# A change to a kernel

A Trainium2 kernel in raw Bass. Each change is traced through the code before it is run; then its result is given, and at the end why.

## The inputs

From the reference program:

~~~python
kernel_name = 'mk_decoder_preln_d1_seqx_r8_495d3c'
~~~

The reference program's inputs, by name, type and shape:

~~~text
x: float32 [4, 256, 256]
ctx_512: float32 [4, 256, 64]
L0_attn_Wqkv: float32 [768, 256]
L0_attn_Wout: float32 [256, 256]
L0_xattn_Wq: float32 [64, 64]
L0_xattn_Wk: float32 [64, 64]
L0_xattn_gamma_raw: float32 []
L0_ffn_gate_w: float32 [256, 64]
L0_ffn_bias: float32 [64]
L0_ffn_w_gate: float32 [64, 256, 96]
L0_ffn_w_up: float32 [64, 256, 96]
L0_ffn_w_down: float32 [64, 96, 256]
L0_ffn_ws_gate: float32 [256, 96]
L0_ffn_ws_up: float32 [256, 96]
L0_ffn_ws_down: float32 [96, 256]
~~~

## The kernel

This version passes the check below. Parts that the changes do not touch are left out, as marked.

~~~python
from contextlib import ExitStack
import numpy as np
import concourse.bass as bass
from concourse import mybir
F32 = mybir.dt.float32
BF16 = mybir.dt.bfloat16
I32 = mybir.dt.int32
ALU = mybir.AluOpType
ACT = mybir.ActivationFunctionType
AX = mybir.AxisListType.X
P = 128
B, S, E = 4, 256, 256
T = B * S
NT = T // P
TPB = S // P
# ... lines 16 to 19 left out
NE, KE, FF = 64, 6, 96
NG, KG = 8, 4
CAP = 2 * (2 * 128 * KE // NE)
CP = 64
SCALE = 2.5
NP = NE // 2
EPG = 8
PPG = EPG // 2
NSM = NE // EPG
GROUPS = ((0, 2), (2, 4), (4, 6), (6, 8))
NG2 = len(GROUPS)
RA = 8
RP = 22
ROW = 3 * E // 2
SLOTS = NE * CAP
FAR = 16384
NX = 4
# ... lines 37 to 43 stand in the diff
TERMS_K = (0, 1, 2, 0, 1, 0)
# ... lines 45 to 57 stand in the diff
AREAS = {"gen": [], "proj": [], "unit": [], "out": []}
USES = {"A1b": ("gen", "xnT"), "A1d": ("gen", "v"), "D1a": ("gen", "aT"), "D1d": ("gen", "onT"), "D1e": ("gen", "att"),
        "D3a": ("gen", "x3T"), "D3b": ("gen", "lg"), "X0": ("proj", "QT"), "X1": ("proj", "KT"), "A1c": ("proj", "qk"), "D1b": ("proj", "otok"),
        "P": ("gen", "pos")}
NORMS = []
for _st, _b in STEPS:
    if _st in USES:
        AREAS[USES[_st][0]].append((USES[_st][1], _b))
    NORMS += {"A1a": [("ln1", _b)], "D1e": [("ln2", _b)], "D2": [("ln3", _b)]}.get(_st, [])
    if _st == "X2":
        AREAS["unit"] += [("sim", 0), ("sim", 1)]
    if _st == "MT" and _b >= 1:
        AREAS["gen"] += [("mT", _b - 1)]
        AREAS["out"] += [(0, _b - 1), (1, _b - 1)]
# ... lines 72 to 80 stand in the diff
    return AREAS[area].index(name)
def decoder_kernel(nc, x, cosT, sinT, ctxT, wxT, wqkvT, woT, gamma, gate_w, bias, w_gu, w_dn, ws_gu, ws_dn, out):
    slot_dram = nc.dram_tensor("slot_rows", [SLOTS, ROW], F32, kind="Internal").ap()
    z_dram = nc.dram_tensor("expert_rows", [T * 8, E], F32, kind="Internal").ap()
    with ExitStack() as ctx:
# ... lines 86 to 89 left out
        def sem(name):
            return ctx.enter_context(nc.semaphore(name))
        res = sb("res", [P, NT, E])
        rows = sb("rows", [P, NT, ROW])
        x3 = rows[:, :, 0:E]
        meta = rows[:, :, E:ROW].rearrange("p t (e v) -> p t e v", v=2)
# ... lines 96 to 98 left out
        ring_dn = sb("ring_dn", [P, RA, 2, E])
        identf = sb("identf", [P, P])
        identb = sb("identb", [P, P], BF16)
        tri = sb("tri", [P, P], BF16)
        ones = sb("ones", [P, P], BF16)
# ... lines 104 to 114 left out
        gam = sb("gam", [P, 4])
# ... lines 116 to 124 left out
        def cut(phase, *shape, dt=F32):
            n = int(np.prod(shape))
            words = n if dt != BF16 else (n + 1) // 2
            a = arena[:, at[phase]:at[phase] + words]
            at[phase] += words
            if dt != F32:
                a = a.bitcast(dt)
            names = "abcde"[:len(shape)]
            if len(shape) > 1:
                a = a.rearrange(f"p ({' '.join(names)}) -> p {' '.join(names)}",
                                **{k: v for k, v in zip(names[1:], shape[1:])})
            return a
# ... lines 137 to 149 left out
        wo = cut(AT, 2, E)
# ... lines 151 to 162 left out
        otok = cut(AT, TPB, E)
        onT = cut(AT, 2, S)
        rec = cut(AT, TPB, H)
        mix = otok
        best = cut(AT, 2, 8)
        ctxs = prob[:, 0, :]
        wx = prob[:, 1, 0:2 * P].rearrange("p (a b) -> p a b", a=2)
# ... lines 170 to 176 stand in the diff
        hi2, lo2, ta2, tb2 = (cut(MO, NT * NG, 2) for _ in range(4))
        hi3, lo3, ta3, tb3 = (cut(MO, NT * NG, 1) for _ in range(4))
        gsum = cut(MO, NT, 12)
        gtop = cut(MO, NT, 8)
        gpick = cut(MO, NT, 8)
        gout = cut(MO, NT, 12)
        gpen = cut(MO, NT, NG)
        cand = cut(MO, NT, NE + 2)
        etop = cut(MO, NT, 8)
        epick = cut(MO, NT, 8)
        eout = cut(MO, NT, NE + 2)
        selb = cut(MO, 2 * NT - 1, NE, dt=BF16)
        wsel = cut(MO, NT, NE)
        wsum = cut(MO, NT)
        kept = cut(MO, NT, NE)
        goal = cut(MO, NT, NE)
        rank = cut(MO, NT, NE)
# ... lines 194 to 196 left out
        xg = arena[:, 0:NX * PPG * ROW].rearrange("p (x q w) -> p x q w", x=NX, q=PPG)
        at[MO] = NX * PPG * ROW + PPG * (ROW + 4)
# ... lines 199 to 211 left out
        zin = cut(MO, NZ, KE, E)
        fin = cut(MO, NZ, E)
        unit = pb("unit", [P, 2, 1024])
        proj = pb("proj", [P, 1024])
        gen = pb("gen", [P, 512])
        outp = pb("outp", [P, 512])
        genb = gen[:, :].bitcast(BF16)
        x_in = [sem(f"x_in{b}") for b in range(B)]
        ctx_in, gamma_in, rope_in, wqkv_in, wo_in, moe_in = (sem(n) for n in ("ctx_in", "gamma_in", "rope_in", "wqkv_in", "wo_in", "moe_in"))
        stack_in = [sem(f"stack_in{b}") for b in range(B)]
        blank_out = sem("blank_out")
        placed = [sem(f"placed{k}") for k in range(KE)]
        z_zeroed = sem("z_zeroed")
        ring_in = [sem(f"ring_in{i}") for i in range(RP)]
        slots_in = [sem(f"slots_in{i}") for i in range(NX)]
        scattered = [sem(f"scattered{i}") for i in range(NY)]
        z_in = [sem(f"z_in{i}") for i in range(NZ)]
        out_done = [sem(f"out_done{i}") for i in range(NZ)]
        dve_step, act_step, pool_step = sem("dve_step"), sem("act_step"), sem("pool_step")
        full = {a: sem(f"{a}_full") for a in AREAS}
        free = {"gen": sem("gen_free"), "proj": sem("proj_free"), "out": sem("out_free"),
# ... lines 233 to 252 stand in the diff
            n = nth(area, name)
            if area == "unit":
                eng.wait_ge(free["unit"][n % 2], n // 2 + 1)
            else:
                eng.wait_ge(free[area], n + 1)
        def unit_free(name):
            return free["unit"][nth("unit", name) % 2]
# ... lines 260 to 264 left out
                return ring[:, s].rearrange("p e c g f -> p e c (g f)")
            return ring2[:, s - RA, 0:8 * FF].rearrange("p (e c n) -> p e c n", e=2, c=2)
        def down_weights(p):
            s = p % RP
# ... lines 269 to 274 stand in the diff
            xv = x.rearrange("(t p) e -> p t e", p=P)
            sp.dma_start(ctxs[0:DC, :], ctxT).then_inc(ctx_in, 16)
            sp.dma_start(wx[0:DC, :, 0:DC], wxT.rearrange("a k n -> k a n")).then_inc(ctx_in, 16)
            sp.dma_start(res[:, 0:TPB, :], xv[:, 0:TPB, :]).then_inc(x_in[0], 16)
            sp.dma_start(wqkv, wqkvT.rearrange("(c p) n -> p c n", p=P)).then_inc(wqkv_in, 16)
            sp.dma_start(cosb, cosT).then_inc(rope_in, 16)
            sp.dma_start(sinb, sinT).then_inc(rope_in, 16)
            sp.dma_start(gam[:, 0:1], gamma.to_broadcast((P, 1))).then_inc(gamma_in, 16)
            for b in range(1, B):
                sp.dma_start(res[:, TPB * b:TPB * b + TPB, :], xv[:, TPB * b:TPB * b + TPB, :]).then_inc(x_in[b], 16)
            sp.dma_start(wo, woT.rearrange("(c p) n -> p c n", p=P)).then_inc(wo_in, 16)
            sp.dma_start(gatew[:, :, :], gate_w.rearrange("(c p) n -> p c n", p=P)).then_inc(moe_in, 16)
            sp.dma_start(wsgu[:, :, :], ws_gu.rearrange("(c p) n -> p c n", p=P)).then_inc(moe_in, 16)
            sp.dma_start(wsdn[:, :], ws_dn).then_inc(moe_in, 16)
            sp.dma_start(biasb[:, :], bias.to_broadcast((P, NE))).then_inc(moe_in, 16)
            def ring_fill(p):
                sp.dma_start(gate_up_weights(p).rearrange("p e c n -> p (e c n)"), w_gu[p]).then_inc(ring_in[p % RP], 16)
                sp.dma_start(down_weights(p)[0:FF].rearrange("p e n -> p (e n)"), w_dn[p]).then_inc(ring_in[p % RP], 16)
            def stack(b, j):
                sp.wait_ge((part0, part1, part2)[j], b + 1)
                for a, dst, terms in ((0, qst, TERMS_Q), (1, kst, TERMS_K)):
                    src = parts[b % 2][:, j, 2 * a:2 * a + 2, :].rearrange("p c s -> p (c s)")
                    for n, term in enumerate(terms):
                        if term == j:
                            to = dst[b % 3][n * D:(n + 1) * D].rearrange("p (g c) s -> p g (c s)", c=2)
                            sp.dma_start(to, src).then_inc(stack_in[b], 16)
            later = {("A2d", 1): range(0, 1), ("A2d", 2): range(1, RA - 6), ("D3a", 1): range(RA - 6, RA + 5), ("D3a", 3): range(RA + 5, RP)}
            for stage, b in STEPS:
                if stage == "A2d":
                    if b >= 3:
                        filled(sp, "unit", (T_UNITS[-1], b - 3))
                    for j in range(3):
                        stack(b, j)
                    if b == B - 1:
                        sp.wait_ge(zero_ready, 1)
                        sp.dma_start(slot_dram.rearrange("(a p) w -> p a w", p=P), blank[:, :].unsqueeze(1).broadcast_to((P, SLOTS // P, ROW))).then_inc(blank_out, 16)
                        zv = z_dram.rearrange("(t p k) n -> t p k n", p=P, k=8)
                        for t in range(NT):
                            sp.dma_start(zv[t, :, 0:KE, :], zero[:, :].unsqueeze(1).broadcast_to((P, KE, E))).then_inc(z_zeroed, 16)
                if (stage, b) == ("D3a", 1):
                    filled(sp, "unit", (T_UNITS[-1], 2))
                    sp.wait_ge(adj_row, B)
                if (stage, b) == ("D3a", B - 1):
                    filled(sp, "gen", ("att", B - 1))
                for p in later.get((stage, b), ()):
                    ring_fill(p)
            def slots(g):
# ... lines 322 to 330 stand in the diff
                slots(g)
            for p in range(NP):
                if p % PPG == PPG - 1 and p // PPG + NX < NSM:
                    slots(p // PPG + NX)
                if p + RP < NP:
                    sp.wait_ge(y_full, p + 1)
                    ring_fill(p + RP)
            for s in range(NY):
                sp.wait_ge(scattered[s], 16 * (NP // NY))
            zv = z_dram.rearrange("(t p k) n -> t p k n", p=P, k=8)
            ov = out.rearrange("(t p) e -> t p e", p=P)
            def rows_in(i):
                t, cols = PIECES[i]
                sp.dma_start(zin[:, i % NZ, :, cols], zv[t, :, 0:KE, cols]).then_inc(z_in[i % NZ], 16)
# ... lines 345 to 351 stand in the diff
            for s in range(NZ):
                sp.wait_ge(out_done[s], 16 * len(range(s, len(PIECES), NZ)))
        @block.tensor
        def _(pe):
            mm = nc.tensor.matmul
            def claim(area, name):
                n = nth(area, name)
                if area == "unit":
                    if n >= 2:
                        pe.wait_ge(free["unit"][n % 2], n // 2)
                elif n >= 1:
                    pe.wait_ge(free[area], n)
            def context_projection(m):
                claim("proj", ("QT", 0) if m == 0 else ("KT", 0))
# ... lines 366 to 368 left out
                for n in range(2):
                    last = mm(proj[:, n * 512:(n + 1) * 512], wx[:, m, :], ctxs[:, n * 512:(n + 1) * 512], start=True, stop=True)
                last.then_inc(full["proj"], 1)
            def similarity():
                emptied(pe, "proj", ("KT", 0))
# ... lines 374 to 387 left out
            def project_qk(b):
# ... lines 389 to 394 left out
                last.then_inc(full["proj"], 1)
# ... lines 396 to 401 left out
            def s_unit(b, key):
# ... lines 403 to 405 left out
                for j in range(1024 // n):
                    h = 1024 // n * u + j
                    area = unit_at((key, b))[:, j * n:(j + 1) * n]
# ... lines 409 to 411 left out
            def t_unit(b, key):
# ... lines 413 to 415 left out
                for j in range(1024 // w):
                    h = 1024 // w * u + j
                    area = unit_at((key, b))[:, j * w:(j + 1) * w]
# ... lines 419 to 447 left out
            def units(n):
                def step(b):
                    if n == 0 and b >= 1:
                        emptied(pe, "gen", ("mT", b - 1))
                    if n == 0 and b < B:
                        pe.wait_ge(stack_in[b], 16 * 2 * len(TERMS_Q))
                    if b >= 1:
                        t_unit(b - 1, T_UNITS[n])
                    if b < B:
                        s_unit(b, S_UNITS[n])
                    if b >= 1 and n >= 3:
                        pv(b - 1, n - 3)
                return step
# ... lines 461 to 470 left out
            def heads_by_token(b):
# ... lines 472 to 476 left out
                last.then_inc(full["proj"], 1)
# ... lines 478 to 499 left out
            def router(b):
# ... lines 501 to 508 left out
            def shared_in(n):
                claim("unit", ("sg", n))
                emptied(pe, "gen", ("x3T", 2 * n + 1))
                for g in range(2):
                    for c in range(2):
                        last = mm(unit_at(("sg", n))[0:FF, g * 512:(g + 1) * 512], wsgu[:, c, g * FF:(g + 1) * FF], x3T[:, c, n * 512:(n + 1) * 512], start=(c == 0), stop=(c == 1))
                last.then_inc(full["unit"], 1)
            def shared_out(n):
                area, to = (("unit", unit_at(("sd", 0))), ("proj", proj))[n]
                claim(area, ("sd", n))
                emptied(pe, "unit", ("sg", n))
                for j in range(4):
                    t = 4 * n + j
                    last = mm(to[:, j * E:(j + 1) * E], hsh[0:FF, t * P:(t + 1) * P], wsdn[:, :], start=True, stop=True)
                last.then_inc(full[area], 1)
            def positions(n):
                claim("gen", ("pos", n))
                pe.wait_ge(sel_ready, n + 1)
                pe.wait_ge(order_ready, 1)
                pe.wait_ge(pick_ready, 1)
                sf = selb.rearrange("p t e -> p (t e)")
                t0, t1 = GROUPS[n]
# ... lines 531 to 539 stand in the diff
                    pe.wait_ge(slots_in[g % NX], 32 * (g // NX + 1))
                if p >= 2:
                    pe.wait_ge(xt_free, p - 1)
                for c in range(2):
                    last = nc.tensor.transpose(unit[:, 0, (p % 2) * 512 + c * P:(p % 2) * 512 + (c + 1) * P], xg[:, g % NX, q, c * P:(c + 1) * P], identf[:, :])
                last.then_inc(xt_full, 1)
            def gate_up(p):
# ... lines 547 to 552 left out
                for c in range(2):
                    for e in range(2):
                        last = mm(unit[CP * e:CP * e + CP, 1, (p % 2) * 512:(p % 2) * 512 + 2 * FF], xgT[:, p % 2, c, CP * e:CP * (e + 1)],
                                  gate_up_weights(p)[:, e, c], start=(c == 0), stop=(c == 1), tile_position=(0, CP * e))
                last.then_inc(gu_full, 1)
            def hidden(p):
                pe.wait_ge(hid_ready, p + 1)
                if p >= 1:
                    pe.wait_ge(ht_free, p)
                nc.tensor.transpose(outp[0:FF, 0:P], hid[:, p % 2, :], identf[:, :]).then_inc(ht_full, 1)
            def down(p):
                pe.wait_ge(ht_free, p + 1)
                if p >= 2:
                    pe.wait_ge(y_free, p - 1)
                for e in range(2):
                    last = mm(proj[CP * e:CP * e + CP, (p % 2) * 512:(p % 2) * 512 + E], hidT[0:FF, p % 2, CP * e:CP * (e + 1)],
                              down_weights(p)[0:FF, e, :], start=True, stop=True, tile_position=(0, CP * e))
                last.then_inc(y_full, 1)
# ... lines 571 to 584 stand in the diff
            keep_clock(WARM)
            for p in range(NP + 3):
                if p < NP:
                    tokens_in(p)
                if 0 <= p - 1 < NP:
                    gate_up(p - 1)
                if 0 <= p - 3 < NP:
                    down(p - 3)
                if 0 <= p - 2 < NP:
# ... lines 594 to 599 stand in the diff
            act_fn = nc.scalar.activation
            def link(ins):
                steps[0] += 1
                ins.then_inc(act_step, 1)
                sc.wait_ge(act_step, steps[0])
            def copy_ctx(name, dst):
                filled(sc, "proj", (name, 0))
                nc.scalar.copy(dst, proj[:, :]).then_inc(free["proj"], 1)
            def similarity():
                sc.wait_ge(gamma_in, 16)
                act_fn(gam[:, 1:2], gam[:, 0:1], ACT.Sigmoid).then_inc(gamma_sig, 1)
                for u in range(2):
                    filled(sc, "unit", ("sim", u))
                    nc.scalar.copy(simS[:, 4 * u:4 * u + 4, :].rearrange("p t s -> p (t s)"), unit[:, u, :]).then_inc(sim_ready, 1)
                    act_fn(adj[:, 4 * u:4 * u + 4, :].rearrange("p t s -> p (t s)"), unit[:, u, :], ACT.Sigmoid,
                           scale=1.0 / (HC * (DC // HC) ** 0.5)).then_inc(free["unit"][u], 1)
            def spread(dst, src, kind, b):
                k = int(kind[2]) - 1
                sc.wait_ge(norm_ready, NORMS.index((kind, b)) + 1)
                for t in range(TPB):
                    ins = act_fn(dst[:, t, :], src[:, t, :], ACT.Identity, bias=shift[:, k, t:t + 1], scale=rstd[:, k, t:t + 1])
# ... lines 621 to 627 left out
            def mixing(b):
                if b == 0:
                    sc.wait_ge(gamma_ready, 1)
                sc.wait_ge(norm_ready, NORMS.index(("ln2", b)) + 1)
# ... lines 632 to 636 left out
            def norm_dims(b):
                filled(sc, "gen", ("xnT", b))
                nc.scalar.copy(xnT[:, b % 2].rearrange("p c s -> p (c s)"), gen[:, :]).then_inc(free["gen"], 1)
            def values(b):
                filled(sc, "gen", ("v", b))
                if b == 0:
                    sc.wait_ge(vaug_ready, 1)
                if b >= 3:
                    filled(sc, "out", (1, b - 3))
                nc.scalar.copy(vaug[:, b % 3, :, :, 0:D], gen[:, :].rearrange("p (t h d) -> p t h d", t=TPB, h=H)).then_inc(free["gen"], 1)
            def first_part(b):
                sc.wait_ge(roped, b + 1)
                if b >= 2:
                    sc.wait_ge(stack_in[b - 2], 16 * 2 * len(TERMS_Q))
                nc.scalar.copy(parts[b % 2][:, 0], qkc).then_inc(part0, 1)
            def second_part(b):
                sc.wait_ge(rest_ready, b + 1)
                nc.scalar.copy(parts[b % 2][:, 1], qkc).then_inc(part1, 1)
            def head_outputs(b, half):
                filled(sc, "out", (half, b))
                if b >= 1:
                    filled(sc, "proj", ("otok", b - 1))
                nc.scalar.copy(oT[:, 2 * half:2 * half + 2, :].rearrange("p g s -> p (g s)"), outp[:, :]).then_inc(free["out"], 1)
            def exponentials(n):
                def step(m):
                    if m == 0:
                        return
                    b = m - 1
                    key = T_UNITS[n]
                    filled(sc, "unit", (key, b))
                    if b == 0 and n == 0:
                        filled(sc, "unit", ("sim", 1))
                    if b >= 1 and n == 0:
                        filled(sc, "out", (1, b - 1))
                    act_fn(prob[:, n, :], unit_at((key, b)), ACT.Exp, scale=D ** -0.5).then_inc(unit_free((key, b)), 1)
                    if n == 5:
                        head_outputs(b, 0)
                return step
# ... lines 675 to 680 stand in the diff
            def x3_dims(b):
# ... lines 682 to 707 stand in the diff
                    sc.wait_ge(gu_full, q + 1)
                    if q >= 2:
                        sc.wait_ge(hid_ready, q - 1)
                    act_fn(act[:, q % 2, :], unit[:, 1, (q % 2) * 512:(q % 2) * 512 + FF], ACT.Silu).then_inc(act_ready, 1)
                if 0 <= p - 3 < NP:
                    q = p - 3
                    sc.wait_ge(y_full, q + 1)
                    if q >= NY:
# ... lines 716 to 721 stand in the diff
            def link(ins):
                steps[0] += 1
                ins.then_inc(pool_step, 1)
                gp.wait_ge(pool_step, steps[0])
            pool = nc.gpsimd
            link(pool.memset(cexp[:, 0:1], -0.5))
            link(pool.memset(identf[:, :], 0.0))
            pool.affine_select(out=identf[:, :], in_=identf[:, :], compare_op=ALU.not_equal, fill=1.0,
                               base=0, pattern=[[-1, P]], channel_multiplier=1).then_inc(ident_ready, 1)
            gp.wait_ge(ident_ready, 1)
            def inverse_root(kind, b):
                n = NORMS.index((kind, b))
# ... lines 734 to 738 left out
                link(pool.tensor_scalar(srs[:, :], mv[:, k, :, 1], EPS, None, ALU.add))
                link(pool.tensor_tensor(rstd[:, k, :], srs[:, :], cexp[:, 0:1].broadcast_to((P, TPB)), ALU.pow))
                if kind == "ln2":
                    link(pool.tensor_scalar(rstd[:, k, :], rstd[:, k, :], gam[:, 2:3], None, ALU.mult))
                    link(pool.tensor_scalar(grow[:, :], rstd[:, k, :], 1.0, None, ALU.add))
                pool.tensor_tensor(shift[:, k, :], nmean[:, :], rstd[:, k, :], ALU.mult).then_inc(norm_ready, 1)
                gp.wait_ge(norm_ready, n + 1)
            def constants():
# ... lines 747 to 750 left out
                link(pool.memset(masks, 0.0))
                link(pool.affine_select(out=masks, in_=masks, compare_op=ALU.is_ge, fill=NEG, base=0,
                                        pattern=[[-1, P]], channel_multiplier=1))
                link(pool.memset(masksT, 0.0))
                link(pool.affine_select(out=masksT, in_=masksT, compare_op=ALU.is_ge, fill=NEG, base=0,
                                        pattern=[[1, P]], channel_multiplier=-1))
                link(pool.memset(nmp, 0.0))
                link(pool.memset(sel, 0.0))
                for j in range(3):
                    end = pool.affine_select(out=sel, in_=sel, compare_op=ALU.not_equal, fill=1.0, base=-16 * j,
                                             pattern=[[-1, H], [0, P]], channel_multiplier=1)
                    if j < 2:
                        link(end)
                end.then_inc(const_ready, 1)
            def gamma_constants():
                gp.wait_ge(gamma_sig, 1)
                link(pool.tensor_scalar(gam[:, 2:3], gam[:, 1:2], -1.0, 1.0, ALU.mult, ALU.add))
                pool.tensor_scalar(gam[:, 3:4], gam[:, 1:2], 0.5, None, ALU.mult).then_inc(gamma_ready, 1)
                gp.wait_ge(gamma_ready, 1)
                link(pool.memset(blank[:, :], 0.0))
                pool.memset(blank[:, E:ROW].rearrange("p (e v) -> p e v", v=2)[:, :, 1], float(FAR)).then_inc(zero_ready, 1)
            def moe_constants():
# ... lines 773 to 779 stand in the diff
                pool.memset(keep[:, :, 0:1], 0.0).then_inc(order_ready, 1)
                gp.wait_ge(order_ready, 1)
            def times_sin(b):
                if b == 0:
                    return
                gp.wait_ge(shuffled, b)
                pool.tensor_tensor(qks, qks, sinb.unsqueeze(1).broadcast_to((P, 4, S)), ALU.mult).then_inc(sin_done, 1)
            def rope_sum(b):
                if b >= 1:
                    gp.wait_ge(sin_done, b + 1)
                    emptied(gp, "proj", ("qk", b))
# ... lines 791 to 803 left out
            def routing_constants(_):
                filled(gp, "gen", ("v", B - 1))
                gp.wait_ge(stack_in[B - 1], 16 * 2 * len(TERMS_Q))
# ... lines 807 to 815 left out
            def place_rows(n):
                if n and len(placements) == NT * KE:
                    gp.wait_ge(blank_out, 16)
                for _ in range(min(n, len(placements))):
                    t, k = placements.pop(0)
                    gp.wait_ge(place_ready, [t0 <= t < t1 for t0, t1 in GROUPS].index(True) + 1)
                    pool.indirect_dma_start(out=slot_dram, out_offset=bass.IndirectOffsetOnAxis(ap=place[:, t, k:k + 1], axis=0),
                                            in_=rows[:, t, :], in_offset=None, bounds_check=last_slot,
                                            oob_is_err=False).then_inc(placed[k], 16)
# ... lines 825 to 832 left out
            gp.wait_ge(x3_ready, B)
# ... lines 834 to 847 left out
        def _(ve):
# ... lines 849 to 856 left out
            def link(ins):
                need(mark(ins))
            def adjacency():
                rounds = (TOPA - 1) // 8
                col = (TOPA - 1) % 8
                for t in range(0, NT, 2):
# ... lines 863 to 876 left out
                    for i in range(2):
                        need(last[i])
                        ins = v.scalar_tensor_tensor(adj[:, t + i, :], simS[:, t + i, :], best[:, i, col:col + 1], adj[:, t + i, :], ALU.is_ge, ALU.mult)
# ... lines 880 to 892 left out
            def stats(kind, b, src):
                k = int(kind[2]) - 1
                if NORMS.index((kind, b)):
                    ve.wait_ge(var_ready, NORMS.index((kind, b)))
                ends = [mark(v.bn_stats(st6[:, t, :], src[:, t, :])) for t in range(TPB)]
                if kind == "ln1" and b:
                    ve.wait_ge(xn_ready, b)
                if kind == "ln3" and b:
                    ve.wait_ge(x3_ready, b)
                for t in range(TPB):
                    need(ends[t])
# ... lines 904 to 909 stand in the diff
            def rows_of(b):
                return res[:, TPB * b:TPB * b + TPB, :]
            def adj_of(b):
                return adj[:, TPB * b:TPB * b + TPB, :]
# ... lines 914 to 916 left out
            def rope_products(b):
                filled(ve, "proj", ("qk", b))
# ... lines 919 to 921 left out
                pv = proj[:, :].rearrange("p (m s) -> p m s", m=4)
                ins = v.stream_shuffle(qks.rearrange("p m s -> p (m s)"), proj[:, :], [i ^ HPC for i in range(32)])
# ... lines 924 to 927 left out
                v.tensor_tensor(qkc, pv, cosb.unsqueeze(1).broadcast_to((P, 4, S)), ALU.mult).then_inc(free["proj"], 1)
                if b == 0:
                    need(done)
                    v.tensor_tensor(qks, qks, sinb.unsqueeze(1).broadcast_to((P, 4, S)), ALU.mult).then_inc(sin_done, 1)
# ... lines 932 to 945 left out
            def shifts_turned(b):
                if b >= 1:
# ... lines 948 to 950 left out
                    v.tensor_copy(nmT, genb[:, 0:S]).then_inc(free["gen"], 1)
            def maxima(i):
                def step(b):
                    if b == B:
                        return
                    key = S_UNITS[i]
                    _, t, u = key
                    n = P * (t + 1)
                    c = 1024 // n
                    filled(ve, "unit", (key, b))
                    v.tensor_reduce(nmax[:, t, c * u:c * u + c], unit_at((key, b)).rearrange("p (h k) -> p h k", k=n), axis=AX,
                                    op=ALU.max, negate=True).then_inc(unit_free((key, b)), 1)
                return step
# ... lines 964 to 974 left out
            def add_transposed(b):
                filled(ve, "gen", ("aT", b))
                v.tensor_tensor(adj_of(b), adj_of(b), gen[:, :].rearrange("p (t e) -> p t e", t=TPB), ALU.add).then_inc(free["gen"], 1)
            def head_average(b):
# ... lines 979 to 981 left out
                if b >= 1:
                    filled(ve, "gen", ("onT", b - 1))
                v.tensor_tensor(otok.rearrange("p t (h d) -> p t h d", d=D), ov[:, :, :, 0:D],
                                rec.unsqueeze(3).broadcast_to((P, TPB, H, D)), ALU.mult).then_inc(free["proj"], 1)
            def attention_residual(b):
                filled(ve, "gen", ("att", b))
                v.tensor_tensor(rows_of(b), rows_of(b), gen[:, :].rearrange("p (t e) -> p t e", t=TPB), ALU.add).then_inc(free["gen"], 1)
                emptied(ve, "gen", ("att", b))
                stats("ln2", b, rows_of(b))
            def mixing(b):
                ve.wait_ge(norm_ready, NORMS.index(("ln2", b)) + 1)
                ve.wait_ge(spread_ready, b + 1)
                for t in range(TPB):
                    r = res[:, TPB * b + t, :]
# ... lines 996 to 998 left out
            def routing(n):
                t0, t1 = GROUPS[n]
                nt = t1 - t0
                ts = slice(t0, t1)
                gs = slice(t0 * NG, t1 * NG)
                if n == 0:
# ... lines 1005 to 1011 stand in the diff
                need(done)
                hi = mark(v.tensor_tensor(hi1[:, gs], g8[:, :, 0:4], g8[:, :, 4:8], ALU.max))
                yield
                lo = mark(v.tensor_tensor(lo1[:, gs], g8[:, :, 0:4], g8[:, :, 4:8], ALU.min))
# ... lines 1016 to 1066 left out
                v.tensor_scalar(chosen, eout[:, ts, 0:NE], -NEG / 10, None, ALU.is_ge).then_inc(sel_ready, 1)
                yield
                fl = lambda a: a.rearrange("p t e -> p (t e)")
                ve.wait_ge(sel_ready, n + 1)
# ... lines 1071 to 1090 left out
                v.tensor_tensor_scan(fl(rank[:, ts]), fl(keep[:, 0:nt, :]), fl(kept[:, ts]), 0.0, ALU.mult, ALU.add).then_inc(free["gen"], 1)
# ... lines 1092 to 1100 left out
                v.tensor_scalar(place[:, ts], top8[:, ts], -1.0, float(FAR), ALU.mult, ALU.add).then_inc(place_ready, 1)
# ... lines 1102 to 1104 left out
            def route_next(n):
# ... lines 1106 to 1109 left out
            def shared_hidden(n):
                ve.wait_ge(sh_act, n + 1)
                cols = slice(n * 512, (n + 1) * 512)
                v.tensor_tensor(hsh[0:FF, cols], ssh[0:FF, cols], unit_at(("sg", n))[0:FF, 512:1024], ALU.mult).then_inc(unit_free(("sg", n)), 1)
            def shared_add(n):
                area, of = (("unit", unit_at(("sd", 0))), ("proj", proj[:, :]))[n]
                filled(ve, area, ("sd", n))
                r = res[:, 4 * n:4 * n + 4, :].rearrange("p t e -> p (t e)")
                v.tensor_tensor(r, r, of, ALU.add).then_inc(free["proj"] if n else unit_free(("sd", 0)), 1)
            def slot_meta(g):
                ve.wait_ge(slots_in[g % NX], 32 * (g // NX + 1))
                if g == 0:
                    ve.wait_ge(moe_pads, 1)
                cols = slice(PPG * g, PPG * (g + 1))
                for e in range(2):
                    first = (g % NX) * PPG * ROW + E + 2 * (EPG * g + e)
                    some = arena[CP * e:CP * e + CAP, first:first + PPG * (ROW + 4)].rearrange("p (q w) -> p q w", q=PPG)
                    v.tensor_copy(wslot[CP * e:CP * e + CAP, cols], some[:, :, 0])
                    ins = v.tensor_copy(rowi[CP * e:CP * e + CAP, cols], some[:, :, 1])
                ins.then_inc(index_ready, 1)
# ... lines 1130 to 1136 stand in the diff
                if stage == "G":
                    route_some(b)
                if stage == "D1a":
                    while at_tile[0] < TPB * (b + 1):
                        fill(1)
                if stage in run:
# ... lines 1143 to 1148 stand in the diff
                if p < NP:
                    ve.wait_ge(xt_full, p + 1)
                    if p >= 2:
                        ve.wait_ge(gu_full, p - 1)
                    if p == 0:
                        ve.wait_ge(moe_pads, 1)
                    v.tensor_copy(xgT[:, p % 2].rearrange("p c (e s) -> p (c e) s", e=2)[:, :, 0:CAP],
                                  unit[:, 0, (p % 2) * 512:(p % 2) * 512 + E].rearrange("p (a s) -> p a s", a=4)[:, :, 0:CAP]).then_inc(xt_free, 1)
                if 0 <= p - 1 < NP:
# ... lines 1158 to 1162 left out
                if 0 <= p - 2 < NP:
                    q = p - 2
                    ve.wait_ge(ht_full, q + 1)
                    if q >= 2:
                        ve.wait_ge(y_full, q - 1)
                    v.tensor_copy(hidT[0:FF, q % 2, :], outp[0:FF, 0:P]).then_inc(ht_free, 1)
# ... lines 1169 to 1175 stand in the diff
                z = zin[:, i % NZ]
                half = mark(v.tensor_tensor(z[:, 0:3, cols], z[:, 0:3, cols], z[:, 3:6, cols], ALU.add))
                need(half)
                pair = mark(v.tensor_tensor(z[:, 0, cols], z[:, 0, cols], z[:, 1, cols], ALU.add))
                rest = mark(v.tensor_tensor(z[:, 2, cols], z[:, 2, cols], res[:, t, cols], ALU.add))
                need(rest)
                v.tensor_tensor(fin[:, i % NZ, cols], z[:, 0, cols], z[:, 2, cols], ALU.add).then_inc(fin_ready, 1)
# ... lines 1183 to 1224 left out
~~~

## The check

Each version is built for the chip and then run in the instruction-level simulator with its race detector on. The run must end, and the outputs must be finite and agree with the reference within bounds. A version can fail by a data race, a semaphore race, a deadlock, NaN or inf, wrong values, a read of memory that it has not written, or a refusal by the build. The simulator fills memory that was never written with NaN and refuses most reads of bytes that still belong to an earlier tile.

## Change 1, to the kernel above

~~~diff
--- before.py
+++ after.py
@@ -37,7 +37,9 @@
 NY = 8
 NZ = 8
 PIECES = [(t, slice(0, E)) for t in range(NT - 1)] + [(NT - 1, slice(0, E // 2)), (NT - 1, slice(E // 2, E))]
-WARM = 14
+BY_PE = (1, 4, 6)
+BY_DVE = tuple(i for i in range(len(PIECES)) if i not in BY_PE)
+WARM_IN, WARM, WARM_OUT = 10, 30, 18
 EPS = 1e-5
 NEG = -1e30
 TERMS_Q = (0, 0, 0, 1, 1, 2)
@@ -45,13 +47,7 @@
 KT = len(TERMS_Q) * D
 HPC = P // D
 STEPS = [(step[:-1] if step[0] not in "FGZ" else step[0], int(step[-1] if step[0] not in "FGZ" else step[1:])) for step in """
-    A1a0 X00 A1a1 A1b0 A1c0 A2a0 X10 A1d0 A2b0 A2c0 A1b1 A1c1 A2d0 X20 A2a1 MT0 A2b1 F27 U00 U10 A2c1 A2d1 A1a2 A1d1 U20
-    A1b2 F13 U30 U40 A1c2 A1d2 A2a2 U50 A2b2 F2 MS0 A1a3 ME0 MT1 F12 A2c2 U01 F8 A1b3 A2d2 U11 A1c3 A2a3 U21 F11 U31 F3
-    A2b3 U41 F2 A2c3 F1 U51 MS1 ME1 F1 MT2 A2d3 F9 U02 F7 A1d3 U12 D1b0 D1a0 D1c0 F5 U22 F1 D1d0 D1e0 F1 U32 U42 F1 D20
-    U52 ME2 MS2 MT3 F8 D3a0 F5 U03 F3 D1a1 F1 U13 D1b1 F1 D3b0 R0 V0 D1c1 U23 D1d1 G21 F7 G1 D1e1 U33 F4 D1a2 U43 G19
-    D21 U53 MS3 P0 MT4 F10 G99 D3a1 ME3 Z6 U04 Z2 D1b2 D3b1 F9 R1 F29 Z4 D1c2 F5 G2 F1 U14 F12 D1d2 G15 U24 F16 G3 D1e2
-    G17 U34 G2 F1 G99 F8 U44 P1 D22 U54 D1a3 ME4 F8 D1b3 F4 D3a2 F18 D1c3 F51 Sa0 G2 F10 Z2 D1d3 D3b2 F6 R2 G7 Z7 F8
-    D1e3 G18 Z4 F22 G8 F6 P2 G6 F1 MS4 D23 Z19 D3a3 F7 G99 F1 Z6 F16 D3b3 F11 R3 Sb0 F7 Z4 Sc0 F27 Z8 F99 Z1
+    A1a0 X00 A1a1 A1b0 A1c0 A2a0 X10 A1d0 A2b0 A2c0 A1b1 A1c1 A2d0 X20 A2a1 MT0 A2b1 F27 U00 U10 A2c1 A2d1 A1a2 A1d1 U20 A1b2 F13 U30 U40 A1c2 A1d2 A2a2 U50 A2b2 F2 MS0 A1a3 ME0 MT1 F12 A2c2 U01 F8 A1b3 A2d2 U11 A1c3 A2a3 U21 F11 U31 F3 A2b3 U41 F2 A2c3 F1 U51 MS1 ME1 F1 MT2 A2d3 F9 U02 F7 A1d3 U12 D1b0 D1a0 D1c0 F5 U22 F1 D1d0 D1e0 F1 U32 U42 F1 D20 U52 ME2 MS2 MT3 F8 D3a0 F5 U03 F3 D1a1 F1 U13 D1b1 F1 D3b0 R0 V0 D1c1 U23 D1d1 G21 F7 G1 D1e1 U33 F4 D1a2 U43 G19 D21 U53 MS3 P0 MT4 F10 G99 D3a1 ME3 Z6 U04 Z2 D1b2 D3b1 F9 R1 F29 Z4 D1c2 F5 G2 F1 U14 F12 D1d2 G15 U24 F16 G3 D1e2 G17 U34 G2 F1 G99 F8 U44 P1 D22 U54 D1a3 ME4 F8 D1b3 F4 D3a2 F18 D1c3 F51 G2 F10 Z2 D1d3 D3b2 F6 R2 G7 Z7 F8 D1e3 G18 Z4 F22 G8 F6 P2 G6 F1 MS4 D23 Z19 D3a3 F7 G99 F1 Z6 F16 D3b3 F11 R3 F7 Z4 F27 Z8 F99 Z1
 """.split()]
 S_UNITS = [("S", 0, 0), ("S", 0, 1), ("S", 1, 0), ("S", 1, 1), ("S", 1, 2), ("S", 1, 3)]
 T_UNITS = [("T", 1, 0), ("T", 0, 0), ("T", 0, 1), ("T", 1, 1), ("T", 0, 2), ("T", 0, 3)]
@@ -72,9 +68,7 @@
     if _st[0] == "U":
         _n = int(_st[1])
         AREAS["unit"] += [(T_UNITS[_n], _b - 1)] * (_b >= 1) + [(S_UNITS[_n], _b)] * (_b < B)
-    if _st in ("Sa", "Sc"):
-        AREAS["unit"] += [("sg" if _st == "Sa" else "sd", _b)]
-AREAS["unit"] += [(_n, _i) for _n, _i in (("sg", 0), ("sd", 0), ("sg", 1)) if (_n, _i) not in AREAS["unit"]]
+AREAS["unit"] += [("sg", 0), ("sg", 1), ("sd", 0)]
 AREAS["gen"] += [("pos", NG2 - 1)]
 AREAS["proj"] += [("sd", 1)]
 def nth(area, name):
@@ -170,7 +164,6 @@
         cq = prob[:, 2, :]
         ck = prob[:, 3, :]
         MO = "moe"
-        logit = cut(MO, NT, NE)
         score = cut(MO, NT, NE)
         sbias = cut(MO, NT, NE)
         hi1, lo1 = cut(MO, NT * NG, 4), cut(MO, NT * NG, 4)
@@ -233,20 +226,20 @@
                 "unit": [sem("unit_free0"), sem("unit_free1")]}
         ident_ready, pads_ready, const_ready, order_ready, pick_ready, moe_pads = (
             sem(n) for n in ("ident_ready", "pads_ready", "const_ready", "order_ready", "pick_ready", "moe_pads"))
-        zero_ready = sem("zero_ready")
+        zero_ready, ones_ready = sem("zero_ready"), sem("ones_ready")
         gamma_sig, gamma_ready, vaug_ready = sem("gamma_sig"), sem("gamma_ready"), sem("vaug_ready")
         var_ready, norm_ready, spread_ready = sem("var_ready"), sem("norm_ready"), sem("spread_ready")
         xn_ready, shuffled, sin_done, roped, part0, rest_ready, part1, part2 = (
             sem(n) for n in ("xn_ready", "shuffled", "sin_done", "roped", "part0", "rest_ready", "part1", "part2"))
         shift_ready, sim_ready, adj_row = (sem(n) for n in ("shift_ready", "sim_ready", "adj_row"))
         x3_ready = sem("x3_ready")
-        score_ready, sel_ready, place_ready = sem("score_ready"), sem("sel_ready"), sem("place_ready")
+        sel_ready, place_ready = sem("sel_ready"), sem("place_ready")
         sh_act = sem("sh_act")
         index_ready = sem("index_ready")
         xt_full, xt_free, gu_full, act_ready, hid_ready, ht_full, ht_free, y_full, y_free = (
             sem(n) for n in ("xt_full", "xt_free", "gu_full", "act_ready", "hid_ready", "ht_full", "ht_free",
                              "y_full", "y_free"))
-        fin_ready = sem("fin_ready")
+        fin_ready, sum_full, sum_free = sem("fin_ready"), sem("sum_full"), sem("sum_free")
         def filled(eng, area, name):
             eng.wait_ge(full[area], nth(area, name) + 1)
         def emptied(eng, area, name):
@@ -269,6 +262,9 @@
             return ring_dn[:, s] if s < RA else ring2[:, s - RA, 8 * FF:].rearrange("p (e n) -> p e n", e=2)
         def probs_at(key):
             return prob[:, T_UNITS.index(key), :]
+        def slot_half(eng, g, e):
+            src = slot_dram[(2 * g + e) * PPG * CAP:(2 * g + e + 1) * PPG * CAP].rearrange("(s q) w -> s (q w)", q=PPG)
+            eng.dma_start(xg[CP * e:CP * e + CAP, g % NX].rearrange("p q w -> p (q w)"), src).then_inc(slots_in[g % NX], 16)
         block = ctx.enter_context(nc.Block())
         @block.sync
         def _(sp):
@@ -322,9 +318,9 @@
                 if g >= NX:
                     sp.wait_ge(xt_full, PPG * (g - NX + 1))
                     sp.wait_ge(index_ready, g - NX + 1)
-                for e in range(2):
-                    src = slot_dram[(2 * g + e) * PPG * CAP:(2 * g + e + 1) * PPG * CAP].rearrange("(s q) w -> s (q w)", q=PPG)
-                    sp.dma_start(xg[CP * e:CP * e + CAP, g % NX].rearrange("p q w -> p (q w)"), src).then_inc(slots_in[g % NX], 16)
+                slot_half(sp, g, 0)
+                if g >= NX:
+                    slot_half(sp, g, 1)
             for k in range(KE):
                 sp.wait_ge(placed[k], 16 * NT)
             for g in range(NX):
@@ -345,7 +341,10 @@
             for i in range(NZ):
                 rows_in(i)
             for i, (t, cols) in enumerate(PIECES):
-                sp.wait_ge(fin_ready, i + 1)
+                if i in BY_PE:
+                    sp.wait_ge(sum_free, BY_PE.index(i) + 1)
+                else:
+                    sp.wait_ge(fin_ready, BY_DVE.index(i) + 1)
                 sp.dma_start(ov[t, :, cols], fin[:, i % NZ, cols]).then_inc(out_done[i % NZ], 16)
                 if i + NZ < len(PIECES):
                     rows_in(i + NZ)
@@ -531,9 +530,9 @@
                 for j in range(t1):
                     last = mm(gen[:, t0 * NE:t1 * NE], ones[:, :] if j else tri[:, :], sf[:, (NT - 1 - j + t0) * NE:(NT - 1 - j + t1) * NE], start=(j == 0), stop=(j == t1 - 1))
                 last.then_inc(full["gen"], 1)
-            def keep_clock(n):
+            def keep_clock(n, area=proj):
                 for _ in range(n):
-                    mm(proj[:, 0:384], ones[:, :], ones[:, :].unsqueeze(1).broadcast_to((P, 3, P)), start=True, stop=True)
+                    mm(area[:, 0:384], ones[:, :], ones[:, :].unsqueeze(1).broadcast_to((P, 3, P)), start=True, stop=True)
             def tokens_in(p):
                 g, q = divmod(p, PPG)
                 if q == 0:
@@ -571,14 +570,16 @@
             run = {"X0": lambda b: context_projection(0), "X1": lambda b: context_projection(1), "X2": lambda b: similarity(),
                    "A1b": transpose_norm, "A1c": project_qk, "A1d": project_v, "MT": shifts_turned, "ME": last_outputs,
                    "D1a": adjacency_turned, "D1b": heads_by_token, "D1d": heads_by_dim, "D1e": project_out,
-                   "D3a": transpose_x3, "D3b": router, "Sa": shared_in, "Sc": shared_out, "P": positions, **{f"U{n}": units(n) for n in range(6)}}
+                   "D3a": transpose_x3, "D3b": router, "P": positions, **{f"U{n}": units(n) for n in range(6)}}
+            pe.wait_ge(ones_ready, 1)
+            keep_clock(WARM_IN)
             for stage, b in STEPS:
                 if stage in run:
                     run[stage](b)
             positions(NG2 - 1)
-            if ("Sc", 0) not in STEPS:
-                shared_out(0)
+            shared_in(0)
             shared_in(1)
+            shared_out(0)
             emptied(pe, "unit", ("sd", 0))
             emptied(pe, "unit", ("sg", 1))
             pe.wait_ge(placed[KE - 3], 16 * NT)
@@ -594,6 +595,19 @@
                     hidden(p - 2)
             pe.wait_ge(y_free, NP)
             shared_out(1)
+            pe.wait_ge(ht_free, NP)
+            keep_clock(WARM_OUT, outp)
+            emptied(pe, "gen", ("pos", NG2 - 1))
+            emptied(pe, "proj", ("sd", 1))
+            for n, i in enumerate(BY_PE):
+                t, cols = PIECES[i]
+                pe.wait_ge(z_in[i % NZ], 16 * (i // NZ + 1))
+                if n >= 2:
+                    pe.wait_ge(sum_free, n - 1)
+                area = gen[:, (n % 2) * E:(n % 2) * E + E]
+                for k in range(KE):
+                    mm(area, identf[:, :], zin[:, i % NZ, k, cols], start=(k == 0), stop=False)
+                mm(area, identf[:, :], res[:, t, cols], start=False, stop=True).then_inc(sum_full, 1)
         @block.scalar
         def _(sc):
             steps = [0]
@@ -675,6 +689,8 @@
             def last_outputs(m):
                 if m >= 1:
                     head_outputs(m - 1, 1)
+                if m == B:
+                    act_fn(gam[:, 0:1], gam[:, 1:2], ACT.Sigmoid)
             def output_dims(b):
                 filled(sc, "gen", ("onT", b))
                 nc.scalar.copy(onT.rearrange("p c s -> p (c s)"), gen[:, :]).then_inc(free["gen"], 1)
@@ -682,26 +698,26 @@
                 moe_input(b)
                 filled(sc, "gen", ("x3T", b))
                 nc.scalar.copy(x3T[:, :, b * S:(b + 1) * S], gen[:, :].rearrange("p (c s) -> p c s", c=2)).then_inc(free["gen"], 1)
-            def logits(b):
+            def scores(b):
+                if b == 0:
+                    filled(sc, "gen", ("v", B - 1))
                 filled(sc, "gen", ("lg", b))
-                nc.scalar.copy(logit[:, TPB * b:TPB * b + TPB, :], gen[:, 0:TPB * NE].rearrange("p (t e) -> p t e", t=TPB)).then_inc(free["gen"], 1)
-            def scores(n):
-                t0, t1 = GROUPS[n]
-                tiles = slice(t0, t1)
-                if n == 0:
-                    filled(sc, "gen", ("v", B - 1))
-                emptied(sc, "gen", ("lg", t1 // TPB - 1))
-                act_fn(score[:, tiles, :], logit[:, tiles, :], ACT.Sigmoid).then_inc(score_ready, 1)
+                act_fn(score[:, TPB * b:TPB * b + TPB, :], gen[:, 0:TPB * NE].rearrange("p (t e) -> p t e", t=TPB), ACT.Sigmoid).then_inc(free["gen"], 1)
             def shared_silu(n):
                 filled(sc, "unit", ("sg", n))
                 act_fn(ssh[0:FF, n * 512:(n + 1) * 512], unit_at(("sg", n))[0:FF, 0:512], ACT.Silu).then_inc(sh_act, 1)
             run = {"X0": lambda b: copy_ctx("QT", cq), "X1": lambda b: copy_ctx("KT", ck), "X2": lambda b: similarity(),
                    "A1a": norm1, "D2": mixing, "A1b": norm_dims, "A1d": values, "A2b": first_part, "A2d": second_part, "ME": last_outputs,
-                   "D1d": output_dims, "D3a": x3_dims, "D3b": logits, "R": scores, "Sa": shared_silu, **{f"U{n}": exponentials(n) for n in range(6)}}
+                   "D1d": output_dims, "D3a": x3_dims, "D3b": scores, **{f"U{n}": exponentials(n) for n in range(6)}}
             for stage, b in STEPS:
                 if stage in run:
                     run[stage](b)
+            shared_silu(0)
             shared_silu(1)
+            for k in range(KE):
+                sc.wait_ge(placed[k], 16 * NT)
+            for g in range(NX):
+                slot_half(sc, g, 1)
             for p in range(NP + 3):
                 if 0 <= p - 1 < NP:
                     q = p - 1
@@ -716,6 +732,9 @@
                         sc.wait_ge(scattered[q % NY], 16 * (q // NY))
                     sc.wait_ge(index_ready, q // PPG + 1)
                     act_fn(yrow[:, q % NY, :], proj[:, (q % 2) * 512:(q % 2) * 512 + E], ACT.Copy, scale=wslot[:, q:q + 1]).then_inc(y_free, 1)
+            for n, i in enumerate(BY_PE):
+                sc.wait_ge(sum_full, n + 1)
+                nc.scalar.copy(fin[:, i % NZ, :], gen[:, (n % 2) * E:(n % 2) * E + E]).then_inc(sum_free, 1)
         @block.gpsimd
         def _(gp):
             steps = [0]
@@ -773,7 +792,6 @@
                 link(pool.memset(tri[:, :], 1.0))
                 link(pool.affine_select(out=tri[:, :], in_=tri[:, :], compare_op=ALU.is_ge, fill=0.0, base=-1,
                                         pattern=[[1, P]], channel_multiplier=-1))
-                link(pool.memset(ones[:, :], 1.0))
                 link(pool.iota(ebase[:, :].rearrange("p (g q e) -> p g q e", q=PPG, e=2), pattern=[[-EPG * CAP, NSM], [-1, PPG], [-PPG * CAP, 2]], base=FAR, channel_multiplier=0, allow_small_or_imprecise_dtypes=True))
                 link(pool.iota(tok8[:, :], pattern=[[8 * P, NT]], base=-1, channel_multiplier=8, allow_small_or_imprecise_dtypes=True))
                 link(pool.memset(keep[:, :, :], 1.0))
@@ -904,6 +922,7 @@
                     ins = v.bn_aggr(mv[:, k, t, :], st6[:, t, :])
                 ins.then_inc(var_ready, 1)
             def pads():
+                v.memset(ones[:, :], 1.0).then_inc(ones_ready, 1)
                 v.memset(ctxs[DC:P, :], 0.0)
                 v.memset(wx[DC:P, :, :], 0.0)
                 v.memset(wx[0:DC, :, DC:P], 0.0).then_inc(pads_ready, 1)
@@ -1005,7 +1024,7 @@
                     ve.wait_ge(stack_in[B - 1], 16 * 2 * len(TERMS_Q))
                     filled(ve, "gen", ("v", B - 1))
                     ve.wait_ge(pick_ready, 1)
-                ve.wait_ge(score_ready, n + 1)
+                emptied(ve, "gen", ("lg", (t1 - 1) // TPB))
                 done = mark(v.tensor_tensor(sbias[:, ts], score[:, ts], biasb[:, :].unsqueeze(1).broadcast_to((P, nt, NE)), ALU.add))
                 yield
                 g8 = sbias[:, ts].rearrange("p t (g j) -> p (t g) j", j=NE // NG)
@@ -1130,7 +1149,7 @@
             pads()
             run = {"A1a": norm1_stats, "A2a": rope_products, "A2b": rope_sum, "A2c": first_rest, "A2d": third_part,
                    "MT": shifts_turned, "MS": shift_parts, "D1a": add_transposed, "D1c": head_average, "D1e": attention_residual,
-                   "D2": mixing, "R": route_next, "Sb": shared_hidden, "Sd": shared_add, **{f"U{n}": maxima(n) for n in range(6)}}
+                   "D2": mixing, "R": route_next, **{f"U{n}": maxima(n) for n in range(6)}}
             for stage, b in STEPS:
                 if stage == "F":
                     fill(b)
@@ -1143,6 +1162,7 @@
                     run[stage](b)
             for _ in routers[NG2 - 1]:
                 pass
+            shared_hidden(0)
             shared_hidden(1)
             shared_add(0)
             for p in range(NP + 3):
@@ -1169,7 +1189,8 @@
                 if p % PPG == 1 and p // PPG < NSM:
                     slot_meta(p // PPG)
             shared_add(1)
-            for i, (t, cols) in enumerate(PIECES):
+            for i in BY_DVE:
+                t, cols = PIECES[i]
                 ve.wait_ge(z_in[i % NZ], 16 * (i // NZ + 1))
                 if i >= NZ:
                     ve.wait_ge(out_done[i % NZ], 16 * (i // NZ))
~~~

### Trace

1. Hunks in order.
- Constants: `BY_PE = (1, 4, 6)`, `BY_DVE` = (0, 2, 3, 5, 7, 8) of 9 pieces; warm counts 10, 30, 18.
- STEPS: `Sa0`, `Sb0`, `Sc0` removed.
- `AREAS["unit"]`: tail becomes sg0, sg1, sd0 (before: sg0, sd0, sg1).
- `logit` removed; later MO cuts move down 512 words.
- Semaphores: `ones_ready`, `sum_full`, `sum_free` added; `score_ready` removed.
- `slot_half(eng, g, e)` added; SP issues half 1 only for `g >= NX`.
- SP output loop waits on `sum_free` or `fin_ready`.
- `keep_clock` takes an area; TensorE warms `proj` at the start.
- TensorE tail: `shared_in(0)`, `shared_in(1)`, `shared_out(0)`.
- TensorE end: warm-up in `outp`, identity sums into `gen`.
- ScalarE: dummy Sigmoid into `gam[:, 0:1]`; `scores` reads `gen` directly; `shared_silu(0)` moved; four `slot_half(sc, g, 1)`; copies `gen` to `fin`.
- `ones` memset moves from GpSimd to VectorE `pads()`.
- VectorE routing waits `emptied(ve, "gen", ("lg", ...))`; `shared_hidden(0)` moved; final loop over `BY_DVE`.

2. Start warm-up. VectorE runs `v.memset(ones...).then_inc(ones_ready, 1)` first, and TensorE waits `ones_ready >= 1` before reading `ones`. The warm-up writes `proj[:, 0:384]`; the next writer is `context_projection(0)` with `start=True`. The Trainium skill, "PSUM — Partial Sum Buffer", states that matmuls start and complete in program order, so the real output lands last. ScalarE reads `proj` only behind `filled(sc, "proj", ...)`. Later reads of `ones` in `positions` follow the same wait. Closed.

3. Unit order. Entries before the tail: 2 sim + 24 T + 24 S = 50. So sg0 is 50 (slot 0), sg1 is 51 (slot 1), sd0 is 52 (slot 0). `claim` for sg0 waits `free0 >= 25`, sg1 `free1 >= 25`, both from attention consumers. sd0 waits `free0 >= 26`, raised by `shared_hidden(0)`, which waited `sh_act >= 1`, so both readers of slot 0 are done. TensorE fills 50, 51, 52 in list order, so `full["unit"]` counts match. `emptied(pe, "unit", ("sd", 0))` needs `free0 >= 27`, from `shared_add(0)`; sg1 needs `free1 >= 26`, from `shared_hidden(1)`. The counts agree.

4. Cycle in the tail? TensorE `positions(3)` waits `sel_ready >= 4`, given by `routers[3]`, which needs lg3 emptied by `scores(3)` inside the ScalarE STEPS loop. The router's scan needs pos3 filled, issued before `shared_in(0)`. VectorE then runs hidden 0, hidden 1, add 0; ScalarE silu 0, silu 1 need only `shared_in(0)` and `(1)`, whose claims need nothing from this tail. `shared_out(0)` needs hidden 0 only. ScalarE waits on `placed[k]` after both silus; placements need `place_ready` from the router, which does not depend on ScalarE's later work. No cycle in the printed lines; GpSimd lines 825 to 847 are left out.

5. Do `ssh`/`hsh` writes move onto live bytes? They now come later than before for n = 0. `res[:, 0:4]` in `shared_add(0)` is updated at the same place as before. `shared_in` reads `x3T`, `wsgu`; they finish before `emptied sg1`, and ScalarE's `xg` DMAs follow `shared_silu(1)`, which follows `filled sg1`. The allocation of `x3T` and the cuts of `ssh`, `hsh` are left out. SP's `xg` loads for g = 0..3 wait only on `placed`, while `shared_in(1)` was already unordered against them by any printed line, so an overlap with `xg` cannot be read from the page either way; the new reads use the same buffers.

6. `scores(b)`. It waits `filled v3` for b = 0 and `filled lg b`, reads PSUM (legal for ScalarE), writes `score[:, 2b:2b+2]` and raises `free["gen"]` once, replacing the one increment of `logits`. The count per gen entry stays 1. Routing n has t1 = 2n+2, so `(t1-1)//TPB` = n: 0, 1, 2, 3. `emptied` waits `free >= nth+1`, met only by that activation, since the next gen fill is claimed behind it. A1d3 precedes D3b0 in STEPS, so the v3 wait is met without a cycle.

7. Layout shift. `score` now takes words 0 to 511 of the arena, where `logit` was. `logits(0)` wrote there with only `filled lg0`; `scores(0)` has that wait plus `filled v3`. `sbias` takes the old `score` range, written by VectorE after `stack_in[3]`, `filled v3`, `pick_ready` and the lg wait, which covers the waits the old `score` write had. The remaining cuts land 512 words lower; the AT cut list is mostly left out, so their overlaps cannot be formed. `at[MO]` is reset at line 198, so later cuts keep their place.

8. Dummy Sigmoid at ME4. It writes `gam[:, 0:1]` and reads `gam[:, 1:2]`, the reverse of `similarity()`'s first activation on the same engine. Is that read-after-write ordered? The first raises `gamma_sig`; GpSimd waits on it and raises `gamma_ready`; `mixing(0)` runs `sc.wait_ge(gamma_ready, 1)` at D20, long before ME4. That chain orders both columns, and the DMA into column 0 behind `gamma_in`. No printed line reads column 0 afterwards.

9. Split slot loads. For g = 0..3, SP loads half 0 and ScalarE half 1, each after all `placed[k] >= 128` (8 placements × 16). Partitions: CAP = 24, so 0 to 23 and 64 to 87, disjoint. Each `slots_in[g]` gets 16 + 16; waits are at 32, the full total, so neither DMA alone meets them. For g = 4, SP waits `xt_full >= 4` and `index_ready >= 1`, both raised after waits for 32, then adds 32 for the wait at 64. g = 7 gives `slots_in[3]` = 64. The Trainium skill, "DMA: Bandwidth & Descriptors", lists ACT as an HWDGE issuer for plain copies. Closed.

10. End warm-up in `outp`. The last reader is VectorE's `hidT` copy with `.then_inc(ht_free, 1)`; `pe.wait_ge(ht_free, NP)` = 32 covers all copies. 384 fp32 columns fit the bank.

11. Identity sums. `emptied gen pos3` frees `gen`. `emptied proj sd1` is raised by `shared_add(1)`, writer of `res[:, 4:8]`; `res[:, 1]` was covered by `emptied sd0`. Pieces 1, 4, 6 are full width, slots 1, 4, 6, wait `z_in >= 16`. All operands are fp32, output 256 columns.

12. Areas. `gen` is `[P, 512]` fp32: 2 KiB per partition, one bank. n = 0 writes columns 0:256, n = 1 columns 256:512, n = 2 columns 0:256 after `sum_free >= 1`. For n = 1 the guard `if n >= 2` is false, so its seven matmuls wait only on `z_in[4]`. ScalarE meanwhile waits `sum_full >= 1` and copies `gen[:, 0:256]`. Does anything order that copy against the n = 1 matmuls? TensorE waits on no `sum_free` before them, and ScalarE does not wait `sum_full >= 2` before the copy. Likewise n = 2 writes 0:256 while ScalarE may read 256:512. All 128 partitions are used, so every quadrant is shared. The Trainium skill, "PSUM — Partial Sum Buffer", states that a TensorE write and a ScalarE read on one bank × quadrant collide even on disjoint columns. The double buffers of the `p` loop in `unit` and `proj` use `(p % 2) * 512`, one bank apart; this one uses `(n % 2) * E`, half a bank. The pair is unordered on every schedule.

13. Values in `gen`. `start=True` for n = 1 clears bits, not data, and group 0 is closed, so sums are right apart from the collision.

14. Output loop. Piece 0 waits `fin_ready >= 1`, then `rows_in(8)` refills `zin` slot 0; piece 1 waits `sum_free >= 1`; piece 8 waits `fin_ready >= 6`, with VectorE waiting `z_in[0] >= 32` and `out_done[0] >= 16`. Six and three increments match.

15. Weighing. Semaphore counts close and no deadlock appears. The unseen overlaps of steps 5 and 7 are possibilities only. The certain fault is step 12: matmuls for piece 4 write bank `gen` unordered against ScalarE's read of piece 1's half. The forecast is a PSUM bank conflict reported as a data race.

Verdict before the run: it fails with a data race (chance of passing: 25 in 100).

### Result

The version failed with a data race.

~~~text
PsumBankConflict: PSUM bank conflict (core 0): PE WRITE(gen) and the earlier Activation READ(gen) both use PSUM bank 6, partitions 0-31, and nothing orders them: the earlier instruction is Activation instruction #163 and engine PE is only synchronized with Activation instructions through #162.
Prior Instruction I-2556 : ACT TensorCopy wait:S[sum_full]>=1 out=[dt.float32@arena_set+20240:[[31744, 128], [1, 256]]] in=[dt.float32@gen_set:[[512, 128], [1, 256]]]  update:S[sum_free]++1
Current Instruction I-2122 :  PE Matmult wait:S[z_in4]>=16 out=[dt.float32@gen_set+256:[[512, 128], [1, 256]]] in=[dt.float32@arena_set+13840:[[31744, 128], [1, 256]], dt.float32@identf_set:[[128, 128], [1, 128]]] start_tensor_calc=True stop_tensor_calc=False tile_size=(128, 128) tile_position=(0, 0) 
~~~

## Trying a fix

Step 12 already found this: I-2556 is ScalarE's piece 1 copy from `gen_set`; I-2122 is the piece 4 matmul at `gen_set+256`, waiting only on `z_in4`. Both use bank 6. The repair must put the two buffers a bank apart; `proj`, already emptied, has two banks.

~~~diff
--- before.py
+++ after.py
@@ -605,5 +605,5 @@
                 if n >= 2:
                     pe.wait_ge(sum_free, n - 1)
-                area = gen[:, (n % 2) * E:(n % 2) * E + E]
+                area = proj[:, (n % 2) * 512:(n % 2) * 512 + E]
                 for k in range(KE):
                     mm(area, identf[:, :], zin[:, i % NZ, k, cols], start=(k == 0), stop=False)
@@ -735,5 +735,5 @@
             for n, i in enumerate(BY_PE):
                 sc.wait_ge(sum_full, n + 1)
-                nc.scalar.copy(fin[:, i % NZ, :], gen[:, (n % 2) * E:(n % 2) * E + E]).then_inc(sum_free, 1)
+                nc.scalar.copy(fin[:, i % NZ, :], proj[:, (n % 2) * 512:(n % 2) * 512 + E]).then_inc(sum_free, 1)
         @block.gpsimd
         def _(gp):
~~~

Pieces 1 and 4 now use different banks of `proj`. Piece 6 returns to the first bank after `sum_free >= 1`. `y_free >= NP` and `emptied(pe, "proj", ("sd", 1))` cover the earlier readers of `proj`. Semaphore counts and space totals stay unchanged. The remaining risk is a fault hidden until now in the last sums, the `fin` writes or the output order; a pass is likely. Chance of passing: 91 in 100.

The patched version passed the check.

The run confirms that sums in the two banks of `proj` pass the check; the patched version was not run on a chip. The patch cures the fault: piece 4's matmuls can still overlap ScalarE's copy of piece 1, and piece 6 reuses the first bank behind `sum_free >= 1`. It gives up no overlap and no part of the change. Buffers a bank apart were not the only repair, as the try's "must" suggests: a wait for `sum_free >= n` before the matmuls of each later trip would also order each pair, but it would give up that overlap; it was not run. The wait `emptied(pe, "gen", ("pos", NG2 - 1))` no longer protects these sums, and no run tested its removal.

## Why change 1 failed

The rule that decides the case is in the Trainium skill, "PSUM — Partial Sum Buffer": two engines on one bank × quadrant collide even on disjoint columns. A chip would be harmed when the two overlap in time (collision error, wrong data read); not run. Before the change, VectorE summed every piece from `zin` in SBUF, so these sums touched no PSUM bank.

The trace in hindsight. The forecast was right. Step 12 decided it. Its second pair (n = 2 writing 0:256 while ScalarE reads 256:512) goes with the same repair; the patched version lacks it. Step 9 miscounts `CAP`: 2 * (2 * 128 * 6 // 64) is 48, not 24, so the two halves are partitions 0 to 47 and 64 to 111; they are still disjoint, and the step's conclusion stands. Step 2 says that ScalarE reads `proj` only behind `filled(sc, "proj", ...)`; its `yrow` activation reads `proj` behind `y_full` instead, long after the start warm-up, so the conclusion of that step stands too. Steps 4, 5 and 7 rested on left-out lines (GpSimd's tail, the arena cuts), and step 7's reading that `logit` began at word 0 assumes an unprinted start for `at[MO]`. The patched version keeps all those edits, so the simulator finds no deadlock, race or unwritten read there; that settles nothing about the chip.

To carry over. When two different engines among TensorE, ScalarE and VectorE access PSUM and nothing orders them, as with a double-buffered matmul output and its reader, check that the two accesses lie in different 2 KiB banks or in different quadrants. An offset of 256 fp32 columns inside a 512-column tensor stays in the same bank.
